# A change to a kernel

A Trainium2 kernel in raw Bass. Each change is traced through the code before it is run; then its result is given, and at the end why.

## The inputs

The reference program's inputs, by name, type and shape:

~~~text
x: float32 [6250, 96]
src: int32 [206250]
dst: int32 [206250]
edge_attr_96: float32 [206250, 96]
L0_gnn_W_self1: float32 [96, 96]
L0_gnn_W_neigh1: float32 [96, 96]
L0_gnn_W_pool: float32 [96, 96]
L0_gnn_b_pool: float32 [96]
L0_gnn_W_self2: float32 [96, 96]
L0_gnn_W_neigh2: float32 [96, 96]
L0_gnn_g1: float32 [96]
L0_gnn_beta1: float32 [96]
L0_gnn_g2: float32 [96]
L0_gnn_beta2: float32 [96]
L1_gnn_Wq: float32 [96, 96]
L1_gnn_bq: float32 [96]
L1_gnn_Wk: float32 [96, 96]
L1_gnn_bk: float32 [96]
L1_gnn_We: float32 [96, 96]
L1_gnn_be: float32 [96]
L1_gnn_Wv: float32 [96, 96]
L1_gnn_bv: float32 [96]
~~~

## The kernel

This version passes the check below. Parts that the changes do not touch are left out, as marked.

~~~python
import concourse.bass as bass
from concourse import mybir
from contextlib import ExitStack
F32 = mybir.dt.float32
BF16 = mybir.dt.bfloat16
I32 = mybir.dt.int32
ALU = mybir.AluOpType
ACT = mybir.ActivationFunctionType
AX = mybir.AxisListType
N, D, E = 6250, 96, 206250
H = 8
HD = D // H
P = 128
J = 4
GE = P * J
FULL = E // GE
TAIL = E - FULL * GE
R = 4
TURNS = -(-(FULL + 1) // R)
NG = TURNS * R
W = 64
NT = -(-N // P)
NFULL = N // P
NTAIL = N - NFULL * P
NP = NT * P
K7 = 7
KC = K7 * P
NK = NT // K7
# ... lines 29 to 34 stand in the diff
PAD_DST = -1
EC = 125
NEC = E // EC
EPS = 1e-5
AHEAD = 4
def build(nc, x, src, dst, src_m, src_t, dst_m, dst_t, prv_m, prv_t, nxt_m, nxt_t, edge_attr, Ws1, Wn1, Wp, bp, Ws2, Wn2,
          g1, be1, g2, be2, Wq, bq, Wk, bk, We, be, Wv, bv, out):
    ctx = ExitStack()
    with ctx:
        def sb(name, shape, dt=F32):
# ... lines 45 to 50 stand in the diff
        stage = sb("stage", [P, NT, 2 * D])
        xT = sb("xT", [DSUM, NP])
        acc = sb("acc", [P, 2, NP])
        qN = acc[:, 1, 0:NT * D].rearrange("p (t c) -> p t c", t=NT)
        dst_i = acc[:, 1, 0:NG * J].bitcast(I32)
        prv_i = acc[:, 1, NG * J:2 * NG * J].bitcast(I32)
        tmpE = acc[:, 1, 2 * NG * J:3 * NG * J].rearrange("p (g j) -> p g j", j=J)
        src_all = sb("src_all", [P, (NG + R) * J], I32)
# ... lines 59 to 61 left out
        idx = sb("idx", [P, R, J], I32)
        kvg = sb("kvg", [P, R, J, 2 * D])
        xg = kvg[:, :, :, 0:DSUM]
        S = sb("S", [P, R, 2 * J, W])
        baseB = S[:, 0, :, :].rearrange("p j w -> p (j w)")[:, 0:NG]
        keepC = sb("keepC", [D, 2, GE], BF16)
        scan = sb("scan", [D, 2, GE])
        scanE = sb("scanE", [P, 2, J, D])
        ea = sb("ea", [P, R, J, D])
        qwin = sb("qwin", [W, R, D])
        eaC = sb("eaC", [DSUM, 2, GE])
        xeC = eaC
        stC = scan[0:W, :, :]
        prod = sb("prod", [P, 2, J * D])
        sc = sb("sc", [P, 2, J * H])
        msg = sb("msg", [P, 2, J, DMSG])
# ... lines 78 to 84 stand in the diff
        w_self2 = sb("w_self2", [D, D])
        w_neigh2 = sb("w_neigh2", [D, D])
        w_pool = sb("w_pool", [DSUM, D])
        w_kv = sb("w_kv", [DSUM, 2 * D])
        w_q = sb("w_q", [DSUM, D])
        w_e = sb("w_e", [DSUM, D])
        gb = sb("gb", [D, 4])
        eps_col = sb("eps_col", [P, 1])
        ones_col = sb("ones_col", [P, 1])
        stats = sb("stats", [D, 2, NCH, 6])
        mv = sb("mv", [D, 2, 2])
        std = sb("std", [D, 2])
        rstd = sb("rstd", [D, 2])
        ga = sb("ga", [D, 2])
        sh = sb("sh", [D, 2])
        shs = sb("shs", [D, 1])
        small = keep[:, :, :].rearrange("p g j -> p (g j)").bitcast(F32)
        lnst = small[:, 0:K7 * 6].rearrange("p (k c) -> p k c", k=K7)
        lnmv = small[:, 64:64 + K7 * 2].rearrange("p (k c) -> p k c", k=K7)
# ... lines 104 to 109 stand in the diff
        spare = flat[:, 0:NG * J].rearrange("p (g j) -> p g j", j=J)
        nxt_i = flat[:, NG * J:2 * NG * J].bitcast(I32)
        flag_i = sb("flag_i", [1, 1], I32)
        ends_i = qwin[0:1, 0:3, :].rearrange("p r c -> p (r c)")[:, 0:2 * EC].rearrange(
            "p (a c) -> p a c", a=2).bitcast(I32)
        hpT = flat[0:D, 0:NP]
        kT, qT, vT = flat[0:D, 0:NP], acc[0:D, 1, :], xT[0:D, :]
# ... lines 117 to 120 left out
        bank = [ctx.enter_context(nc.psum_tensor(f"bank{k}", [P, 512], F32)) for k in range(8)]
        s_x, s_w, s_wb, s_gb = sem("s_x"), sem("s_w"), sem("s_wb"), sem("s_gb")
        s_src, s_dst, s_prv, s_nxt = sem("s_src"), sem("s_dst"), sem("s_prv"), sem("s_nxt")
        s_kvtab, s_out = sem("s_kvtab"), sem("s_out")
        s_gat = [sem(f"s_gat{r}") for r in range(R)]
        s_kvg = [sem(f"s_kvg{r}") for r in range(R)]
        s_ea = [sem(f"s_ea{r}") for r in range(R)]
        s_qw = [sem(f"s_qw{r}") for r in range(R)]
        s_tail = sem("s_tail")
# ... lines 130 to 136 stand in the diff
                                                              sem("s_bcp"), sem("s_max"), sem("s_acc"),
                                                              sem("s_accm"))
        s_deg, s_mean, s_lin, s_linc, s_bn, s_std = (sem("s_deg"), sem("s_mean"), sem("s_lin"), sem("s_linc"),
                                                     sem("s_bn"), sem("s_std"))
# ... lines 141 to 147 stand in the diff
        s_msg, s_agg, s_acc2 = sem("s_msg"), sem("s_agg"), sem("s_acc2")
        s_bad, s_flag, s_flag_c = sem("s_bad"), sem("s_flag"), sem("s_flag_c")
        s_ends, s_used, s_edge, s_made0 = sem("s_ends"), sem("s_used"), sem("s_edge"), sem("s_made0")
        s_hp, s_hpc = sem("s_hp"), sem("s_hpc")
        s_ends2, s_used2, s_edge2, s_made1, s_kqv, s_kqvc, s_mask = (
            sem("s_ends2"), sem("s_used2"), sem("s_edge2"), sem("s_made1"), sem("s_kqv"), sem("s_kqvc"),
            sem("s_mask"))
        s_eaT, s_eaTc, s_eE, s_kq, s_kqe, s_dot, s_dotc, s_w2, s_wd = (
            sem("s_eaT"), sem("s_eaTc"), sem("s_eE"), sem("s_kq"), sem("s_kqe"), sem("s_dot"), sem("s_dotc"),
            sem("s_w2"), sem("s_wd"))
        s_tick = sem("s_tick")
        s_wv, s_nz, s_hn, s_add, s_lst2, s_mv2, s_sd2, s_rs2, s_nb2, s_fin = (
            sem("s_wv"), sem("s_nz"), sem("s_hn"), sem("s_add"), sem("s_lst2"), sem("s_mv2"), sem("s_sd2"),
            sem("s_rs2"), sem("s_nb2"), sem("s_fin"))
        def ready(i, r):
            return i * R + (r + 1 + AHEAD)
        def freed(i, r, depth):
            return i * R + (r + 1 + AHEAD - depth)
        def landed(i, r, per_turn):
            return (i + r // R) * per_turn + per_turn
# ... lines 168 to 180 stand in the diff
            return eng.If(flag > 0)
        block = ctx.enter_context(nc.Block())
        @block.sync
        def _(sp):
            def edges(to, main, tail, done):
                n = tail.shape[0]
                sp.dma_start(to[:, 0:FULL * J], main).then_inc(done, 16)
                sp.dma_start(to[0:n // J, FULL * J:(FULL + 1) * J],
# ... lines 189 to 191 left out
            sp.wait_ge(s_pads, 1)
            edges(src_all, src_m, src_t, s_src)
            sp.wait_ge(s_pads, 2)
            edges(dst_i, dst_m, dst_t, s_dst)
            sp.wait_ge(s_pads, 3)
            edges(prv_i, prv_m, prv_t, s_prv)
            sp.wait_ge(s_pads, 4)
            edges(nxt_i, nxt_m, nxt_t, s_nxt)
            sp.wait_ge(s_zero, 1)
            sp.dma_start(xN[:, 0:NFULL, :], x[0:NFULL * P, :].rearrange("(t p) c -> p t c", p=P)).then_inc(s_x, 16)
            sp.dma_start(xN[0:NTAIL, NFULL, :], x[NFULL * P:N, :]).then_inc(s_x, 16)
# ... lines 203 to 208 left out
            with nc.allow_non_contiguous_dma(reason="four columns of 96 numbers"):
                for n, v in enumerate((g1, be1, g2, be2)):
                    sp.dma_start(gb[:, n:n + 1], v.rearrange("(c a) -> c a", a=1)).then_inc(s_gb, 16)
            def load_ends(c, done):
                for n, a in enumerate((src, dst)):
                    sp.dma_start(ends_i[:, n, :], a[bass.ds(c * EC, EC)].rearrange("(a c) -> a c", a=1)
                                 ).then_inc(done, 16)
            with irregular(sp):
# ... lines 217 to 222 stand in the diff
                for table, rows in ((kv_table, stage), (q_table, qN)):
                    sp.dma_start(table[bass.ds(i * KC, KC), :].rearrange("(t p) c -> p t c", p=P),
                                 rows[:, bass.ds(i * K7, K7), :]).then_inc(s_kvtab, 16)
            sp.wait_ge(s_kvtab, 32 * NK)
            ea_v = edge_attr[0:FULL * GE, :].rearrange("(g p j) c -> p g (j c)", p=P, j=J)
            def load_group(i, r, ea_src):
# ... lines 229 to 233 left out
                sp.dma_start(qwin[:, r, :], q_table[bass.ds(base, W), :]).then_inc(s_qw[r], 16)
# ... lines 235 to 239 left out
            def tail_load(g, r):
# ... lines 241 to 251 left out
                else:
                    sp.sem_inc(s_ea[r], 16)
# ... lines 254 to 260 left out
            def store(i, tiles):
                sp.wait_ge(s_fin, i * K7 + K7)
                sp.dma_start(out[bass.ds(i * KC, tiles * P), :].rearrange("(t p) c -> p t c", p=P),
                             xN[:, bass.ds(i * K7, tiles), :]).then_inc(s_out, 16)
# ... lines 265 to 267 left out
            sp.dma_start(out[NFULL * P:N, :], xN[0:NTAIL, NFULL, :]).then_inc(s_out, 16)
            sp.wait_ge(s_out, 16 * (NK + 1))
        @block.gpsimd
        def _(pool):
            pool.memset(xN[:, NFULL, :], 0.0).then_inc(s_zero, 1)
            pool.memset(ident[:, :], 0.0).then_inc(s_iden, 1)
# ... lines 274 to 282 left out
            pool.tensor_copy(identb[:, :], ident[:, :]).then_inc(s_iden, 1)
            def gathers(table, to, s_i, s_free, s_done):
                def gather(i, r):
                    pool.wait_ge(s_i, ready(i, r))
                    pool.sem_inc(s_tick, 1)
                    pool.wait_ge(s_free, freed(i, r, R))
                    pool.sem_inc(s_tick, 1)
                    some = 1 if isinstance(i, int) and i * R + r > FULL else J
                    for j in range(some):
                        pool.indirect_dma_start(
                            out=to[:, r, j, :], out_offset=None, in_=table,
                            in_offset=bass.IndirectOffsetOnAxis(ap=idx[:, r, j:j + 1], axis=0)
                        ).then_inc(s_done[r], 16 * J // some)
                with pool.Fori(0, TURNS - 1) as i:
                    for r in range(R):
                        gather(i, r)
                for r in range(R):
# ... lines 300 to 306 stand in the diff
                pool.sem_inc(s_tick, 1)
                pool.tensor_tensor(acc[0:D, 0, at], acc[0:D, 1, at], xT[0:D, at], ALU.add).then_inc(s_h, 1)
            pool.wait_ge(s_hN, NK)
            pool.memset(acc[:, 0, :], 0.0).then_inc(s_free0, 1)
            pool.wait_ge(s_kvtab, 32 * NK)
            gathers(kv_table, kvg, s_idx2, s_msg, s_kvg)
            with irregular(pool):
                pool.wait_ge(s_msg, NG + AHEAD)
# ... lines 315 to 325 left out
        def copy_indices(act, i, r, s_done, s_i):
            act.wait_ge(s_done[r % R], landed(i, r, 16 * J))
            act.copy(idx[:, r % R, :], src_all[:, bass.ds((i * R + (r + R)) * J, J)]).then_inc(s_i, 1)
        @block.scalar
# ... lines 330 to 341 stand in the diff
                    act.wait_ge(s_xe, ready(i, r))
                    act.wait_ge(s_scan, freed(i, r, 2))
                    act.copy(xeC[0:D, r % 2, :], bank[0][0:D, :])
                    act.copy(keepC[:, r % 2, :], bank[1][0:D, :]).then_inc(s_xec, 1)
                def back_copy(r):
                    act.wait_ge(s_back, ready(i, r))
                    act.wait_ge(s_max, freed(i, r, 2))
                    act.copy(scanE[:, r % 2, :, :],
                             bank[4 + r % 2][:, 0:J * D].rearrange("p (j c) -> p j c", j=J)).then_inc(s_bcp, 1)
                for r in steps:
                    if live(r):
                        front_copy(r)
# ... lines 354 to 368 stand in the diff
            def nodes(i, steps, live):
                def branch2(t):
                    o2 = acc[0:D, 1, bass.ds(t * KC, KC)]
                    act.activation(o2, o2, ACT.Identity, bias=shs[:, :], scale=ga[:, 1:2]).then_inc(s_u, 1)
                def transposed(t):
                    act.wait_ge(s_x1T, t + 1)
                    for h, (k0, k1) in enumerate(HALVES):
                        last = act.copy(xT[0:D, bass.ds(t * KC + k0 * P, (k1 - k0) * P)],
                                        bank[2 + h][0:D, 0:(k1 - k0) * P])
                    last.then_inc(s_x1c, 1)
# ... lines 379 to 385 left out
                def normalize(t):
                    act.wait_ge(s_mv, t + 1)
                    act.activation(lnr[:, :], lnmv[:, :, 1:2].rearrange("p t a -> p (t a)"), ACT.Sqrt,
                                   bias=eps_col[:, :]).then_inc(s_sd, 1)
                    act.wait_ge(s_nb, t + 1)
                    for k in range(K7):
                        last = act.activation(xN[:, bass.ds(t * K7 + k, 1), :].rearrange("p a c -> p (a c)"),
                                              bank[k // 4][:, (k % 4) * D:(k % 4 + 1) * D], ACT.Identity,
                                              bias=lnb[:, k:k + 1], scale=lnr[:, k:k + 1])
                    last.then_inc(s_x1, 1)
# ... lines 396 to 405 left out
            act.copy(idx[:, :, :].rearrange("p r j -> p (r j)"), src_all[:, 0:R * J]).then_inc(s_idx2, R + AHEAD)
            def turn2(i, steps, live):
                def T_copy(r):
                    act.wait_ge(s_T, ready(i, r))
# ... lines 410 to 424 left out
            with irregular(act):
                with act.Fori(0, NEC) as c:
                    act.wait_ge(s_eaT, c + 1)
                    act.copy(eaC[0:D, 0, 0:EC], bank[0][0:D, 0:EC]).then_inc(s_eaTc, 1)
                    act.wait_ge(s_dotc, c + 1)
                    act.activation(weight, weight, ACT.Exp).then_inc(s_w2, 1)
            def last_norm(i, steps, live):
# ... lines 432 to 439 left out
                if live(0):
                    wait_past(act, s_fin, i * K7)
                    act.wait_ge(s_mv2, i + 1)
                    act.activation(lnr[:, :],
                                   lnmv[:, :, 1:2].rearrange("p t a -> p (t a)"), ACT.Sqrt,
                                   bias=eps_col[:, :]).then_inc(s_sd2, 1)
            pipeline(act, last_norm, 1, NK, 1)
        @block.vector
        def _(dve):
            steps = [0]
            def step(ins):
                steps[0] += 1
                ins.then_inc(s_v, 1)
                dve.wait_ge(s_v, steps[0])
            for s in (s_S, s_scan, s_acc, s_accm, s_S2, s_p1, s_p2, s_p3, s_clip, s_msg, s_acc2):
                dve.sem_inc(s, AHEAD)
            pad = FULL * J
            dve.memset(src_all[:, pad:], 0).then_inc(s_pads, 1)
            dve.memset(dst_i[:, pad:], PAD_DST).then_inc(s_pads, 1)
# ... lines 459 to 464 stand in the diff
            dve.wait_ge(s_base, 1)
            dve.wait_ge(s_baseP, 1)
            step(dve.tensor_scalar(baseB[:, :], bank[7][:, 0:NG], float(N - W), 0.0, ALU.min, ALU.max))
            dve.tensor_copy(base_i[:, :], baseB[0:1, :]).then_inc(s_base, 1)
            step(dve.tensor_tensor(rel[:, :, 0, :], tmpE[:, :, :],
                                   baseB[:, :].unsqueeze(2).to_broadcast([P, NG, J]), ALU.subtract))
# ... lines 471 to 474 left out
            step(dve.tensor_tensor(spare, tmpE[:, :, :], nxt_i[:, :].rearrange("p (g j) -> p g j", j=J),
                                   ALU.not_equal))
            step(dve.scalar_tensor_tensor(out=spare, in0=rel[:, :, 0, :], scalar=1.0, in1=spare,
                                          op0=ALU.add, op1=ALU.mult))
            dve.tensor_scalar_add(rel[:, :, 1, :], spare, -1.0).then_inc(s_rel, 1)
            dve.wait_ge(s_rel, 1)
            step(dve.scalar_tensor_tensor(out=spare, in0=before, scalar=0.0, in1=tmpE[:, :, :], op0=ALU.add,
# ... lines 482 to 497 stand in the diff
                dve.wait_ge(s_used, freed(i, r, R))
                dve.tensor_tensor(S[:, r % R, 0:cols * J, :], iotaW[:, :].unsqueeze(1).to_broadcast([P, cols * J, W]),
# ... lines 500 to 506 stand in the diff
                def running_max(r):
                    dve.wait_ge(s_hpT, ready(i, r))
                    dve.wait_ge(s_back, freed(i, r, 2))
                    dve.wait_ge(s_scan, freed(i, r, 1))
                    dve.tensor_tensor_scan(out=scan[:, r % 2, :], data0=keepC[:, r % 2, :],
                                           data1=bank[2 + r % 2][0:D, :],
                                           initial=scan[:, (r + 1) % 2, GE - 1:GE], op0=ALU.mult,
                                           op1=ALU.max).then_inc(s_scan, 1)
                def add_window(r, rows, m, s_part, s_own):
                    base = dve.value_load(base_i[0:1, bass.ds(i * R + r, 1)], min_val=0, max_val=N - W)
                    dve.wait_ge(s_part, ready(i, r))
# ... lines 518 to 525 stand in the diff
                    if live(r):
# ... lines 527 to 533 stand in the diff
            with irregular(dve):
                with dve.Fori(0, NCH) as c:
                    dve.wait_ge(s_hp, c + 1)
                    dve.tensor_scalar_max(hpT[:, bass.ds(c * CH, CH)], bank[0][0:D, 0:CH], 0.0).then_inc(s_hpc, 1)
                dve.wait_ge(s_hpc, NCH)
                dve.sem_inc(s_used, 1)
                dve.memset(acc[0:DSUM, :, :], 0.0).then_inc(s_edge, 2)
                with dve.Fori(0, NEC) as c:
                    dve.wait_ge(s_ends, c * 32 + 32)
                    dve.sem_inc(s_tick, 1)
                    with dve.Fori(0, EC) as e:
# ... lines 545 to 547 left out
                        dve.sem_inc(s_tick, 1)
                        to_sum, to_max = acc[0:DSUM, 0, bass.ds(b, 1)], acc[0:D, 1, bass.ds(b, 1)]
                        dve.tensor_tensor(to_sum, to_sum, xT[:, bass.ds(a, 1)], ALU.add).then_inc(s_edge, 1)
                        dve.tensor_tensor(to_max, to_max, hpT[:, bass.ds(a, 1)], ALU.max).then_inc(s_edge, 1)
# ... lines 552 to 577 stand in the diff
            dve.sem_inc(s_bn, 1)
            dve.wait_ge(s_std, 1)
            dve.wait_ge(s_gb, 64)
            step(dve.reciprocal(rstd[:, :], std[:, :]))
            gv = gb[:, :].rearrange("p (m k) -> p m k", k=2)
            step(dve.tensor_tensor(ga[:, :], rstd[:, :], gv[:, :, 0], ALU.mult))
            step(dve.tensor_tensor(sh[:, :], ga[:, :], mv[:, :, 0], ALU.mult))
            step(dve.tensor_tensor(sh[:, :], gv[:, :, 1], sh[:, :], ALU.subtract))
            dve.tensor_tensor(shs[:, :], sh[:, 0:1], sh[:, 1:2], ALU.add).then_inc(s_z, 1)
            dve.wait_ge(s_wb, 160)
            step(dve.tensor_scalar_mul(w_q[:, :], w_q[:, :], float(HD) ** -0.5))
            def layer_norm_stats(i, source, s_st, s_m):
                dve.sem_inc(s_tick, 1)
# ... lines 591 to 593 left out
                dve.sem_inc(s_tick, 1)
                for k in range(K7):
                    last = dve.bn_aggr(lnmv[:, k, :], lnst[:, k, :])
                last.then_inc(s_m, 1)
            def layer_norm_scale(i, s_s, s_r, s_n):
                dve.wait_ge(s_s, i + 1)
                dve.reciprocal(lnr[:, :], lnr[:, :]).then_inc(s_r, 1)
                dve.wait_ge(s_r, i + 1)
                dve.scalar_tensor_tensor(out=lnb[:, :], in0=lnmv[:, :, 0:1].rearrange("p t a -> p (t a)"),
                                         scalar=-1.0, in1=lnr[:, :], op0=ALU.mult, op1=ALU.mult).then_inc(s_n, 1)
            def nodes(i, steps, live):
                def leaky(t):
                    o1, o2 = acc[0:D, 0, bass.ds(t * KC, KC)], acc[0:D, 1, bass.ds(t * KC, KC)]
                    dve.wait_ge(s_u, t + 1)
                    dve.scalar_tensor_tensor(out=o1, in0=o1, scalar=ga[:, 0:1], in1=o2, op0=ALU.mult,
                                             op1=ALU.add).then_inc(s_z, 1)
# ... lines 610 to 619 left out
                for r in steps:
# ... lines 621 to 625 left out
                                         s_lst, s_mv)
                    if live(r - 1):
                        layer_norm_scale(i + (r - 1), s_sd, s_rs, s_nb)
# ... lines 629 to 635 stand in the diff
                    at = bass.ds(c * CH, CH)
                    dve.wait_ge(s_kqv, c + 1)
                    for n, to in enumerate((kT, qT, vT)):
                        last = dve.tensor_copy(to[:, at], bank[n][0:D, 0:CH])
                    last.then_inc(s_kqvc, 1)
                dve.wait_ge(s_kqvc, NCH)
                dve.memset(msgs[D:DMSG, 0:EC], 1.0)
                dve.sem_inc(s_used2, 1)
                dve.memset(acc[0:DMSG, 0, :], 0.0).then_inc(s_edge2, 1)
                dve.wait_ge(s_edge2, 1)
                with dve.Fori(0, NEC) as c:
                    dve.wait_ge(s_ends2, c * 48 + 48)
                    dve.sem_inc(s_tick, 1)
                    with dve.Fori(0, EC) as e:
                        a, b = (dve.value_load(ends_i[0:1, n, bass.ds(e, 1)], min_val=0, max_val=N - 1)
                                for n in range(2))
                        dve.tensor_tensor(kq[:, bass.ds(e, 1)], kT[:, bass.ds(a, 1)], qT[:, bass.ds(b, 1)],
                                          ALU.mult).then_inc(s_kq, 1)
# ... lines 654 to 656 left out
                    dve.tensor_tensor(kq, kq, bank[1][0:D, 0:EC], ALU.mult).then_inc(s_kqe, 1)
# ... lines 658 to 661 left out
                    dve.tensor_tensor(weighted, vE, weight, ALU.mult).then_inc(s_wd, 1)
                    dve.wait_ge(s_wd, c + 1)
                    dve.sem_inc(s_tick, 1)
                    with dve.Fori(0, EC) as e:
                        b = dve.value_load(ends_i[0:1, 1, bass.ds(e, 1)], min_val=0, max_val=N - 1)
                        dve.wait_ge(s_edge2, c * EC + e + 1)
                        dve.sem_inc(s_tick, 1)
                        to = acc[0:DMSG, 0, bass.ds(b, 1)]
                        dve.tensor_tensor(to, to, weighted[:, bass.ds(e, 1)], ALU.add).then_inc(s_edge2, 1)
                    dve.sem_inc(s_used2, 1)
                dve.wait_ge(s_edge2, E + 1)
                dve.sem_inc(s_made1, 1)
# ... lines 674 to 728 left out
            def last_norm(i, steps, live):
                if live(0):
# ... lines 731 to 737 left out
                    for k0, k1, rows in parts:
                        last = dve.tensor_scalar_add(nz[:, k0:k1, :], rows[:, :, D:DMSG], 1e-6)
                    last.then_inc(s_nz, 1)
                    dve.wait_ge(s_nz, i * 2 + 1)
                    dve.reciprocal(nz[:, :, :], nz[:, :, :]).then_inc(s_nz, 1)
                    dve.wait_ge(s_nz, i * 2 + 2)
                    wait_past(dve, s_add, i)
                    for k0, k1, rows in parts:
                        dve.tensor_tensor(hn[:, k0:k1, :].rearrange("p k (h d) -> p k h d", d=HD),
                                          rows[:, :, 0:D].rearrange("p k (h d) -> p k h d", d=HD),
                                          nz[:, k0:k1, :].unsqueeze(3).to_broadcast([P, k1 - k0, H, HD]),
                                          ALU.mult).then_inc(s_hn, 1)
                    dve.wait_ge(s_hn, i * 2 + 2)
                    dve.tensor_tensor(xN[:, own, :], xN[:, own, :], hn[:, :, :], ALU.add).then_inc(s_add, 1)
                if live(-1):
                    layer_norm_scale(i - 1, s_sd2, s_rs2, s_nb2)
                if live(0):
                    dve.wait_ge(s_add, i + 1)
                    wait_past(dve, s_mv2, i)
                    layer_norm_stats(i, lambda k: xN[:, bass.ds(i * K7 + k, 1), :].rearrange("p a c -> p (a c)"),
                                     s_lst2, s_mv2)
            pipeline(dve, last_norm, 1, NK, 1)
        @block.tensor
        def _(pe):
            for s in (s_xe, s_hpT, s_sum, s_back, s_max, s_T, s_EQ, s_agg):
                pe.sem_inc(s, AHEAD)
# ... lines 764 to 778 stand in the diff
                    pe.wait_ge(s_gat[r], landed(i, r, 16 * J))
                    pe.wait_ge(s_xec, freed(i, r, 1))
                    for j in range(J):
                        pe.transpose(bank[0][0:D, j:GE:J], xg[:, r, j, 0:D], ident[:, :])
                    for j in range(J):
                        last = pe.matmul(bank[1][0:D, j:GE:J],
                                         keep[:, bass.ds(i * R + r, 1), j].to_broadcast([P, D]), identb[:, :],
                                         start=True, stop=True)
                    last.then_inc(s_xe, 1)
                def pool_layer(r):
                    b = r % 2
                    pe.wait_ge(s_xec, ready(i, r))
                    pe.wait_ge(s_scan, freed(i, r, 2))
                    pe.matmul(bank[2 + b][0:D, :], w_pool[:, :], xeC[:, b, :], start=True,
                              stop=True).then_inc(s_hpT, 1)
# ... lines 794 to 799 stand in the diff
                    last.then_inc(s_sum, 1)
                def back(r):
                    b = r % 2
                    pe.wait_ge(s_scan, ready(i, r))
                    pe.wait_ge(s_bcp, freed(i, r, 2))
                    for j in range(J):
                        last = pe.transpose(bank[4 + b][:, j * D:(j + 1) * D], scan[:, b, j:GE:J], ident[0:D, 0:D])
                    last.then_inc(s_back, 1)
                def ends(r):
                    b = r % 2
                    pe.wait_ge(s_bcp, ready(i, r))
                    pe.wait_ge(s_accm, freed(i, r, 1))
                    for j in range(J):
                        last = pe.matmul(bank[7][0:D, 0:W], scanE[:, b, j, :], S[:, r % R, J + j, :],
                                         start=j == 0, stop=j == J - 1)
                    last.then_inc(s_max, 1)
                for r in steps:
# ... lines 817 to 820 left out
                    if live(r - 3):
                        ends(r - 3)
                    if live(r):
# ... lines 824 to 830 stand in the diff
                with pe.Fori(0, NCH) as c:
                    pe.matmul(bank[0][0:D, 0:CH], w_pool[:, :], xT[:, bass.ds(c * CH, CH)], start=True,
                              stop=True).then_inc(s_hp, 1)
# ... lines 834 to 857 stand in the diff
                    wait_past(pe, s_x1, i - 1)
                    for k in range(K7):
                        at = ((i - 1) * K7 + k) * P
                        last = pe.transpose(bank[k // 4][:, (k % 4) * D:(k % 4 + 1) * D], acc[0:D, 0, at:at + P],
                                            ident[0:D, 0:D])
                    last.then_inc(s_hN, 1)
                t = i - 2
                if t >= 0:
                    pe.wait_ge(s_x1, t + 1)
                    wait_past(pe, s_x1c, t)
                    for k in range(K7):
                        last = pe.transpose(bank[2 + k // 4][0:D, (k % 4) * P:(k % 4 + 1) * P],
                                            xN[:, t * K7 + k, :], ident[:, :])
                    last.then_inc(s_x1T, 1)
                    pe.wait_ge(s_x1c, t + 1)
                    for k in range(K7):
                        before, turn = (k - 4, t) if k >= 4 else (k + 4 if k < 3 else 3, t - 1)
                        if turn >= 0:
                            if before % 2:
                                pe.wait_ge(s_kvA, turn * 3 + before // 2 + 1)
                            else:
                                pe.wait_ge(s_kvD, turn * 4 + before // 2 + 1)
# ... lines 880 to 883 left out
            pe.wait_ge(s_kvA, 3 * NK)
            pe.wait_ge(s_kvD, 4 * NK)
            def turn2(i, steps, live):
                def transposes(r):
# ... lines 888 to 890 left out
                    pe.wait_ge(s_S2, ready(i, r))
                    for j in range(J):
                        pe.transpose(bank[0][0:D, j * P:(j + 1) * P], ea[:, r, j, :], ident[:, :])
                    for j in range(J):
                        last = pe.transpose(bank[1][0:W, j * P:(j + 1) * P], S[:, r % R, j, :], ident[:, :])
                    last.then_inc(s_T, 1)
                def expand(r):
                    b = r % 2
                    pe.wait_ge(s_tc, ready(i, r))
# ... lines 900 to 904 left out
                    for j in range(J):
                        last = pe.matmul(bank[4 + b][:, j * D:(j + 1) * D], stC[:, b, j * P:(j + 1) * P],
                                         qwin[:, r % R, :], start=True, stop=True)
                    last.then_inc(s_EQ, 1)
                def aggregate(r):
# ... lines 910 to 912 left out
                    for j in range(J):
                        last = pe.matmul(bank[6 + b][0:DMSG, 0:W], msg[:, b, j, :], S[:, r % R, j, :],
# ... lines 915 to 925 left out
            with irregular(pe):
                with pe.Fori(0, NCH) as c:
                    at = bass.ds(c * CH, CH)
                    for n, w in enumerate((w_kv[:, 0:D], w_q[:, :], w_kv[:, D:2 * D])):
                        last = pe.matmul(bank[n][0:D, 0:CH], w, xT[:, at], start=True, stop=True)
# ... lines 931 to 942 left out
            for i in range(NK):
                wait_past(pe, s_hn, i * 2)
                for k in range(K7):
                    at = (i * K7 + k) * P
                    last = pe.transpose(bank[k // 4][:, (k % 4) * DMSG:(k % 4 + 1) * DMSG], acc[0:DMSG, 0, at:at + P],
# ... lines 948 to 975 left out
~~~

## The check

Each version is built for the chip and then run in the instruction-level simulator with its race detector on. The run must end, and the outputs must be finite and agree with the reference within bounds. A version can fail by a data race, a semaphore race, a deadlock, NaN or inf, wrong values, a read of memory that it has not written, or a refusal by the build. The simulator fills memory that was never written with NaN and refuses most reads of bytes that still belong to an earlier tile. The race detector takes semaphore waits and drains, with what follows from them, as order. Queue order serves between TensorE's matmuls and transposes, except in the row-tile case below; on another engine it does not order a compute instruction's write after an earlier compute instruction's read, whatever the distance. It also counts as data races, when nothing orders them, two engines on one PSUM bank and 32-partition quadrant, reads included; two matmuls from different row tiles of one tiling mode into one bank and quadrant; and two Pool instructions in which different Q7 cores both read or both write the same 16 partitions, the cores being counted from each operand's start partition. A wait on an engine's compute instruction covers its earlier compute instructions. Most reads of SBUF or PSUM bytes last written under another tensor's name are refused, padding included.

## Change 1, to the kernel above

~~~diff
--- before.py
+++ after.py
@@ -29,6 +29,8 @@
 NCH = 14
 CH = NP // NCH
 LAST = N - (NCH - 1) * CH
+TRANS = 3
+XTURNS = -(-NT // (TRANS * R))
 HALVES = ((0, 4), (4, K7))
 DSUM = D + 1
 DMSG = D + H
@@ -45,6 +47,7 @@
             return ctx.enter_context(nc.sbuf_tensor(name, shape, dt))
         def sem(name):
             return ctx.enter_context(nc.semaphore(name))
+        counts_row = nc.dram_tensor("counts_row", (NP,), F32, kind="Internal").ap()
         kv_table = nc.dram_tensor("kv_table", (NP, 2 * D), F32, kind="Internal").ap()
         q_table = nc.dram_tensor("q_table", (NP, D), F32, kind="Internal").ap()
         xN = sb("xN", [P, NT, D])
@@ -78,7 +81,6 @@
         ident = sb("ident", [P, P])
         identb = sb("identb", [P, P], BF16)
         first_row = sb("first_row", [P, P])
-        last_row = sb("last_row", [DSUM, D])
         iotaW = sb("iotaW", [P, W])
         w_self1 = sb("w_self1", [D, D])
         w_neigh1 = sb("w_neigh1", [D, D])
@@ -104,6 +106,8 @@
         lnr = small[:, 192:192 + K7]
         lnb = small[:, 256:256 + K7]
         nz = small[:, 320:320 + K7 * H].rearrange("p (k h) -> p k h", k=K7)
+        counts = small[:, 64:64 + NT]
+        countsB = stage[:, :, :].rearrange("p t c -> p (t c)")[0:D, 0:NP]
         hn = prod[:, :, :].rearrange("p b c -> p (b c)")[:, 0:K7 * D].rearrange("p (k c) -> p k c", k=K7)
         flat = stage[:, :, :].rearrange("p t c -> p (t c)")
         bad = sb("bad", [P, 2])
@@ -130,7 +134,7 @@
         s_zero, s_pads, s_iden = sem("s_zero"), sem("s_pads"), sem("s_iden")
         s_v = sem("s_v")
         s_base, s_baseP, s_rel = sem("s_base"), sem("s_baseP"), sem("s_rel")
-        s_xT_p, s_xT_c, s_ones = sem("s_xT_p"), sem("s_xT_c"), sem("s_ones")
+        s_ones = sem("s_ones")
         s_idx, s_free0, s_S, s_xe, s_xec, s_hpT = (sem("s_idx"), sem("s_free0"), sem("s_S"), sem("s_xe"),
                                                    sem("s_xec"), sem("s_hpT"))
         s_sum, s_scan, s_back, s_bcp, s_max, s_acc, s_accm = (sem("s_sum"), sem("s_scan"), sem("s_back"),
@@ -141,7 +145,7 @@
         s_stat, s_u, s_z, s_hN, s_lst, s_mv, s_sd, s_rs, s_nb, s_x1 = (
             sem("s_stat"), sem("s_u"), sem("s_z"), sem("s_hN"), sem("s_lst"), sem("s_mv"), sem("s_sd"), sem("s_rs"),
             sem("s_nb"), sem("s_x1"))
-        s_h = sem("s_h")
+        s_h, s_row = sem("s_h"), sem("s_row")
         s_x1T, s_x1c, s_kv, s_kvD, s_kvA = sem("s_x1T"), sem("s_x1c"), sem("s_kv"), sem("s_kvD"), sem("s_kvA")
         s_idx2, s_S2, s_T, s_tc, s_EQ = sem("s_idx2"), sem("s_S2"), sem("s_T"), sem("s_tc"), sem("s_EQ")
         s_p1, s_p2, s_p3, s_clip, s_exp = sem("s_p1"), sem("s_p2"), sem("s_p3"), sem("s_clip"), sem("s_exp")
@@ -168,13 +172,16 @@
         def wait_past(eng, s, value):
             if not (isinstance(value, int) and value <= 0):
                 eng.wait_ge(s, value)
-        def pipeline(eng, turn, lag, turns=TURNS, per=R):
-            peel = -(-lag // per)
+        def pipeline(eng, turn, lag, turns=TURNS, per=R, peel=0):
+            peel = max(peel, -(-lag // per))
             for p in range(peel):
                 turn(p, range(per), lambda r: p * per + r >= 0)
             with eng.Fori(peel, turns) as i:
                 turn(i, range(per), lambda r: True)
             turn(turns, range(lag), lambda r: r < 0)
+        def own_tiles(i, r):
+            g = i * R + r if isinstance(i, int) else NG
+            return range(min(g * TRANS, NT), min((g + 1) * TRANS, NT))
         def irregular(eng):
             eng.wait_ge(s_flag_c, 1)
             flag = eng.value_load(flag_i[0:1, 0:1], min_val=0, max_val=2 * E)
@@ -217,6 +224,13 @@
                 with sp.Fori(0, NEC) as c:
                     sp.wait_ge(s_used, c + 1)
                     load_ends(c, s_ends)
+            sp.wait_ge(s_deg, 1)
+            sp.dma_start(counts, acc[D:DSUM, 0, :].rearrange("a (p t) -> (a p) t", t=NT)).then_inc(s_row, 16)
+            sp.wait_ge(s_deg, 2)
+            sp.dma_start(counts_row.rearrange("(p t) -> p t", t=NT), counts).then_inc(s_row, 16)
+            sp.wait_ge(s_row, 32)
+            sp.dma_start(countsB, counts_row.rearrange("(a n) -> a n", a=1).to_broadcast([D, NP])
+                         ).then_inc(s_row, 16)
             with sp.Fori(0, NK) as i:
                 sp.wait_ge(s_kvD, i * 4 + 4)
                 sp.wait_ge(s_kvA, i * 3 + 3)
@@ -300,7 +314,6 @@
                     gather(TURNS - 1, r)
             pool.wait_ge(s_ones, 1)
             gathers(x, kvg[:, :, :, 0:D], s_idx, s_sum, s_gat)
-            pool.wait_ge(s_xT_c, NT)
             with pool.Fori(0, NK) as i:
                 at = bass.ds(i * KC, KC)
                 pool.wait_ge(s_z, i * 2 + 3)
@@ -330,12 +343,15 @@
         def _(act):
             for s in (s_xec, s_bcp, s_tc, s_exp):
                 act.sem_inc(s, AHEAD)
+            act.wait_ge(s_pads, 1)
+            act.copy(idx[:, 0, :], src_all[:, FULL * J + J:FULL * J + 2 * J])
             act.wait_ge(s_src, 48)
             act.copy(idx[:, :, :].rearrange("p r j -> p (r j)"), src_all[:, 0:R * J]).then_inc(s_idx, R + AHEAD)
-            with act.Fori(0, NK) as i:
-                for k in range(K7):
-                    act.wait_ge(s_xT_p, i * K7 + (k + 1))
-                    act.copy(xT[0:D, bass.ds((i * K7 + k) * P, P)], bank[k][0:D, 0:P]).then_inc(s_xT_c, 1)
+            act.wait_ge(s_ones, 2)
+            act.copy(xT[D:DSUM, :], ones_col[D:DSUM, :].to_broadcast([1, NP]))
+            act.copy(eaC[D:DSUM, :, :].rearrange("p b e -> p (b e)"), ones_col[D:DSUM, :].to_broadcast([1, 2 * GE]))
+            act.wait_ge(s_bad, 1)
+            act.copy(acc[:, 1, NP // 2:NP], acc[:, 0, NP // 2:NP]).then_inc(s_free0, 1)
             def turn1(i, steps, live):
                 def front_copy(r):
                     copy_indices(act, i, r, s_gat, s_idx)
@@ -354,15 +370,15 @@
                     if live(r - 2):
                         back_copy(r - 2)
             pipeline(act, turn1, 2)
-            def linear(i, steps, live):
-                for r in steps:
-                    if live(r - 1):
-                        c = i * 2 + (r - 1)
-                        act.wait_ge(s_lin, c + 1)
-                        for m in range(2):
-                            last = act.copy(acc[0:D, m, bass.ds(c * CH, CH)], bank[2 + 2 * m + (r - 1) % 2][0:D, 0:CH])
-                        last.then_inc(s_linc, 1)
-            pipeline(act, linear, 1, NCH // 2, 2)
+            def linear(m, first):
+                def chunk(i, steps, live):
+                    for r in steps:
+                        c = i * 2 + r
+                        act.wait_ge(s_lin, c + (first + 1))
+                        act.copy(acc[0:D, m, bass.ds(c * CH, CH)], bank[r % 2][0:D, 0:CH]).then_inc(s_linc, 1)
+                return chunk
+            pipeline(act, linear(1, 0), 0, NCH // 2, 2)
+            pipeline(act, linear(0, NCH), 0, NCH // 2, 2)
             act.wait_ge(s_bn, 1)
             act.activation(std[:, :], mv[:, :, 1], ACT.Sqrt, bias=eps_col[0:D, :]).then_inc(s_std, 1)
             act.wait_ge(s_z, 1)
@@ -459,6 +475,9 @@
             dve.memset(prv_i[:, pad:], PAD_DST - 1).then_inc(s_pads, 1)
             dve.memset(nxt_i[:, pad:], PAD_DST - 1).then_inc(s_pads, 1)
             dve.memset(kvg[:, :, :, D:DSUM], 1.0).then_inc(s_ones, 1)
+            dve.memset(ones_col[:, :], 1.0).then_inc(s_ones, 1)
+            dve.memset(eps_col[:, :], EPS)
+            dve.memset(scan[:, 1, GE - 1:GE], 0.0)
             dve.memset(acc[:, 0, :], 0.0).then_inc(s_free0, 1)
             dve.wait_ge(s_dst, 48)
             dve.tensor_copy(tmpE[:, :, :], dst_i[:, :].rearrange("p (g j) -> p g j", j=J)).then_inc(s_base, 1)
@@ -482,16 +501,8 @@
                                           op1=ALU.is_gt, accum_out=bad[:, 0:1]))
             step(dve.tensor_scalar(spare, rel[:, :, 0, :], float(W - 1), 0.0, ALU.is_gt, ALU.add,
                                    accum_out=bad[:, 1:2]))
-            step(dve.tensor_tensor(bad[:, 0:1], bad[:, 0:1], bad[:, 1:2], ALU.add))
-            dve.memset(acc[:, 1, :], 0.0).then_inc(s_free0, 1)
-            dve.memset(scan[:, 1, GE - 1:GE], 0.0)
-            dve.memset(xT[D:DSUM, :], 1.0)
-            dve.memset(eaC[D:DSUM, :, :], 1.0)
-            dve.memset(last_row[0:D, :], 0.0)
-            dve.memset(last_row[D:DSUM, :], 1.0)
-            dve.memset(eps_col[:, :], EPS)
-            step(dve.memset(ones_col[:, :], 1.0))
-            dve.sem_inc(s_bad, 1)
+            dve.tensor_tensor(bad[:, 0:1], bad[:, 0:1], bad[:, 1:2], ALU.add).then_inc(s_bad, 1)
+            dve.memset(acc[:, 1, 0:NP // 2], 0.0).then_inc(s_free0, 1)
             dve.wait_ge(s_flag, 1)
             dve.tensor_copy(flag_i[:, :], bank[7][0:1, 0:1]).then_inc(s_flag_c, 1)
             def one_hot(i, r, cols, s_used, s_made):
@@ -500,7 +511,7 @@
                                   rel[:, bass.ds(i * R + r, 1), 0:cols, :].rearrange("p a b j -> p (a b j)")
                                   .unsqueeze(2).to_broadcast([P, cols * J, W]),
                                   ALU.is_equal).then_inc(s_made, 1)
-            dve.wait_ge(s_free0, 2)
+            dve.wait_ge(s_free0, 3)
             dve.wait_ge(s_iden, 6)
             dve.wait_ge(s_base, 2)
             def turn1(i, steps, live):
@@ -518,8 +529,14 @@
                     dve.wait_ge(s_own, freed(i, r, 1))
                     a = acc[0:rows, m, bass.ds(base, W)]
                     dve.tensor_tensor(a, a, bank[6 + m][0:rows, 0:W], ALU.add).then_inc(s_own, 1)
+                def features(i, r):
+                    tiles = own_tiles(i, r)
+                    if len(tiles):
+                        dve.wait_ge(s_sum, ready(i, r))
+                        dve.tensor_copy(xT[0:D, tiles[0] * P:(tiles[-1] + 1) * P], bank[6][0:D, W:W + len(tiles) * P])
                 for r in steps:
                     if live(r - 1):
+                        features(i, r - 1)
                         add_window(r - 1, DSUM, 0, s_sum, s_acc)
                     if live(r - 4):
                         add_window(r - 4, D, 1, s_max, s_accm)
@@ -527,7 +544,7 @@
                         one_hot(i, r, 2, s_max, s_S)
                     if live(r - 2):
                         running_max(r - 2)
-            pipeline(dve, turn1, 4)
+            pipeline(dve, turn1, 4, peel=XTURNS + 1)
             dve.wait_ge(s_acc, NG + AHEAD)
             dve.wait_ge(s_accm, NG + AHEAD)
             dve.wait_ge(s_scan, NG + AHEAD)
@@ -552,26 +569,28 @@
                     dve.sem_inc(s_used, 1)
                 dve.wait_ge(s_edge, 2 * E + 2)
                 dve.sem_inc(s_made0, 1)
-            def linear(i, steps, live):
-                for r in steps:
-                    if live(r):
-                        c, b = i * 2 + r, r % 2
-                        dve.wait_ge(s_deg, c + 1)
-                        dve.tensor_scalar_max(scan[:, b, 0:CH], bank[b][0:D, 0:CH], 1.0).then_inc(s_mean, 1)
-                        dve.wait_ge(s_mean, c * 3 + 1)
-                        dve.reciprocal(scan[:, b, 0:CH], scan[:, b, 0:CH]).then_inc(s_mean, 1)
-                        dve.wait_ge(s_mean, c * 3 + 2)
-                        a = acc[0:D, 0, bass.ds(c * CH, CH)]
-                        dve.tensor_tensor(a, a, scan[:, b, 0:CH], ALU.mult).then_inc(s_mean, 1)
-                    if live(r - 2):
-                        c = i * 2 + (r - 2)
-                        cols = LAST if isinstance(c, int) and c == NCH - 1 else CH
-                        dve.wait_ge(s_linc, c + 1)
-                        dve.sem_inc(s_tick, 1)
-                        for m in range(2):
+            dve.sem_inc(s_deg, 1)
+            dve.wait_ge(s_row, 16)
+            step(dve.tensor_scalar_max(counts, counts, 1.0))
+            dve.reciprocal(counts, counts).then_inc(s_deg, 1)
+            def linear(m, first):
+                def chunk(i, steps, live):
+                    for r in steps:
+                        if m == 0 and live(r):
+                            c = i * 2 + r
+                            a = acc[0:D, 0, bass.ds(c * CH, CH)]
+                            dve.tensor_tensor(a, a, countsB[:, bass.ds(c * CH, CH)], ALU.mult).then_inc(s_mean, 1)
+                        if live(r - 2):
+                            c = i * 2 + (r - 2)
+                            cols = LAST if isinstance(c, int) and c == NCH - 1 else CH
+                            dve.wait_ge(s_linc, c + (first + 1))
+                            dve.sem_inc(s_tick, 1)
                             dve.bn_stats(stats[:, m, bass.ds(c, 1), :].rearrange("p a c -> p (a c)"),
                                          acc[0:D, m, bass.ds(c * CH, cols)]).then_inc(s_stat, 1)
-            pipeline(dve, linear, 2, NCH // 2, 2)
+                return chunk
+            pipeline(dve, linear(1, 0), 2, NCH // 2, 2)
+            dve.wait_ge(s_row, 48)
+            pipeline(dve, linear(0, NCH), 2, NCH // 2, 2)
             dve.wait_ge(s_stat, 2 * NCH)
             for m in range(2):
                 step(dve.bn_aggr(mv[:, m, :], stats[:, m, :, :].rearrange("p n c -> p (n c)")))
@@ -629,7 +648,7 @@
                     if live(r - 2):
                         copies(i + (r - 2))
             pipeline(dve, nodes, 2, NK, 1)
-            dve.wait_ge(s_free0, 3)
+            dve.wait_ge(s_free0, 4)
             def general_attention(dve):
                 dve.wait_ge(s_kvtab, 32 * NK)
                 with dve.Fori(0, NCH) as c:
@@ -764,15 +783,10 @@
             pe.wait_ge(s_iden, 6)
             pe.wait_ge(s_base, 1)
             pe.matmul(bank[7][:, 0:NG], first_row[:, :], tmpE[:, :, 0], start=True, stop=True).then_inc(s_baseP, 1)
-            pe.wait_ge(s_x, 32)
-            for i in range(NK):
-                for k in range(K7):
-                    wait_past(pe, s_xT_c, (i - 1) * K7 + k + 1)
-                    pe.transpose(bank[k][0:D, 0:P], xN[:, i * K7 + k, :], ident[:, :]).then_inc(s_xT_p, 1)
             pe.wait_ge(s_bad, 1)
             pe.matmul(bank[7][0:1, 0:1], bad[:, 0:1], ones_col[:, :], start=True, stop=True).then_inc(s_flag, 1)
+            pe.wait_ge(s_x, 32)
             pe.wait_ge(s_wb, 160)
-            pe.wait_ge(s_xT_c, NT)
             pe.wait_ge(s_rel, 1)
             def turn1(i, steps, live):
                 def front(r):
@@ -794,6 +808,8 @@
                 def sums(r):
                     pe.wait_ge(s_S, ready(i, r))
                     pe.wait_ge(s_acc, freed(i, r, 1))
+                    for n, t in enumerate(own_tiles(i, r)):
+                        pe.transpose(bank[6][0:D, W + n * P:W + (n + 1) * P], xN[:, t, :], ident[:, :])
                     for j in range(J):
                         last = pe.matmul(bank[6][0:DSUM, 0:W], xg[:, r, j, :], S[:, r % R, j, :],
                                          start=j == 0, stop=j == J - 1)
@@ -824,7 +840,7 @@
                         sums(r)
                     if live(r - 2):
                         back(r - 2)
-            pipeline(pe, turn1, 3)
+            pipeline(pe, turn1, 3, peel=XTURNS)
             pe.wait_ge(s_acc, NG + AHEAD)
             pe.wait_ge(s_accm, NG + AHEAD)
             with irregular(pe):
@@ -834,24 +850,20 @@
                     pe.wait_ge(s_hpc, c + 1)
                 pe.wait_ge(s_made0, 1)
             pe.wait_ge(s_w, 64)
-            def linear(i, steps, live):
-                for r in steps:
-                    if live(r):
-                        c, b = i * 2 + r, r % 2
-                        wait_past(pe, s_mean, (c - 2) * 3 + 1)
-                        pe.matmul(bank[b][0:D, 0:CH], last_row[:, :], acc[0:DSUM, 0, bass.ds(c * CH, CH)],
-                                  start=True, stop=True).then_inc(s_deg, 1)
-                    if live(r - 1):
-                        c, b = i * 2 + (r - 1), (r - 1) % 2
+            def linear(m, first, ws, wn):
+                def chunk(i, steps, live):
+                    for r in steps:
+                        c = i * 2 + r
                         at = bass.ds(c * CH, CH)
-                        pe.wait_ge(s_mean, c * 3 + 3)
-                        wait_past(pe, s_linc, c - 1)
-                        for m, (ws, wn) in enumerate(((w_self1, w_neigh1), (w_self2, w_neigh2))):
-                            o = bank[2 + 2 * m + b][0:D, 0:CH]
-                            pe.matmul(o, ws[:, :], xT[0:D, at], start=True, stop=False)
-                            last = pe.matmul(o, wn[:, :], acc[0:D, m, at], start=False, stop=True)
-                        last.then_inc(s_lin, 1)
-            pipeline(pe, linear, 1, NCH // 2, 2)
+                        if m == 0:
+                            pe.wait_ge(s_mean, c + 1)
+                        wait_past(pe, s_linc, c + (first - 1))
+                        o = bank[r % 2][0:D, 0:CH]
+                        pe.matmul(o, ws[:, :], xT[0:D, at], start=True, stop=False)
+                        pe.matmul(o, wn[:, :], acc[0:D, m, at], start=False, stop=True).then_inc(s_lin, 1)
+                return chunk
+            pipeline(pe, linear(1, 0, w_self2, w_neigh2), 0, NCH // 2, 2, peel=1)
+            pipeline(pe, linear(0, NCH, w_self1, w_neigh1), 0, NCH // 2, 2)
             for i in range(NK + 2):
                 if 1 <= i <= NK:
                     pe.wait_ge(s_h, i)
~~~

### Trace

1. The hunks in order.
 - Constants `TRANS = 3`, `XTURNS`; new DRAM tensor `counts_row`; `last_row` removed.
 - Views `counts` (in `keep`) and `countsB` (in `stage`).
 - Semaphores `s_xT_p`, `s_xT_c` removed, `s_row` added.
 - `pipeline` gains `peel`; `own_tiles` is new.
 - SP: three DMAs for the degree row, on `s_deg` and `s_row`.
 - Pool: the `s_xT_c` wait goes.
 - ACT: an early copy into `idx[:, 0, :]`; ones into row 96 of `xT` and `eaC`; half of `acc[:, 1]` zeroed; `linear` run once per m.
 - DVE: memsets moved, `s_bad` attached to an instruction, `s_free0` targets 3 and 4, `features`, counts, new `linear`.
 - PE: transposes of `xN` moved into `sums` (bank 6), `linear` on banks 0 and 1.

2. Sizes: NT = 49, NP = 6272, FULL = 402, TURNS = 101, NG = 404, CH = 448, NCH = 14, XTURNS = ceil(49/12) = 5. `own_tiles` for g = 0 gives tiles 0..2, for g = 15 tiles 45..47, for g = 16 tile 48 alone, from g = 17 nothing. Does every tile fall in a peeled turn? PE runs `sums(r)` with int i for g = 0..19. DVE runs `features(i, r - 1)` in turns 0..5, g = 0..22. A register i gives g = NG, an empty range, as does int i = 101. All 49 tiles are covered on both sides.

3. Bank 6: the columns reach 64 + 384 = 448, inside 512. Does the `start=j == 0` matmul damage the transposes? By the Trainium skill's page on PSUM, a first matmul clears the bank's written bits, not data; the transposes precede it, and DVE then only reads. Accumulation stays in columns 0:64 and begins after them.

4. Can PE overwrite bank 6 while `features` reads? PE does `wait_ge(s_acc, freed(i, r, 1))`: for g = 0 that is 4 (the AHEAD), for g = 1 it is 5, set by group 0's `add_window`, which follows `features` on DVE. That wait covers the copy. `features` itself waits `s_sum` at `ready(i, r)`, which comes after the transposes. `xN` is loaded by `s_x` 32, its padding zeroed before through `s_zero`.

5. `xT[0:D]` is written by DVE under its own name up to 49*128 = 6272. PE reads it after `s_acc` NG + AHEAD. Pool reads it after `s_z`, a DVE increment later in that queue. The removed `s_xT_c` waits lose nothing.

6. Row 96: `act.wait_ge(s_ones, 2)` needs both DVE increments, the second on `ones_col`. `ones_col[D:DSUM]` starts at partition 96, as do the outputs. PE reads `eaC` only after `s_xec`, incremented later by ACT, so both rows are complete. Moved memsets of `eps_col` and `scan[:, 1, GE - 1:GE]` precede many `step` waits, so the first `initial=` read is ordered.

7. The `acc[:, 1]` split is at 3136. DVE clears 0:3136, which holds `dst_i` (0:1616) and most of `prv_i` (1616:3232). ACT fills 3136:6272 from zeroed `acc[:, 0]`; `tmpE` is at 3232:4848. Is `tmpE` still read? `s_bad` rises on the `bad` add, after stepped DVE uses; PE's read of `tmpE` was awaited by `dve.wait_ge(s_baseP, 1)`. `wait_ge(s_free0, 3)` needs DVE's two increments and ACT's one; Pool's memset is the fourth, far later behind `s_hN`. DVE cannot write `acc[:, 0]` before ACT has read it.

8. The flag matmul now waits `s_bad`, which is on the completing add; `ones_col` is earlier on DVE and therefore covered. Lines reading `keep` and `spare` partly stand left out; the printed steps end before `s_bad`.

9. The early ACT copy reads `src_all` columns 1612:1616, padded by the memset before `s_pads` 1; the tail DMA writes 1608:1612. Disjoint. It writes `idx[:, 0, :]`, then ACT overwrites all of `idx` after `s_src` 48, with no wait on the first copy. Is that a race? It is one engine writing twice, with no reader between. The check names a write after an earlier read as unordered in a queue; this pair is write after write. ScalarE's queue is strict FIFO by the Trainium skill's PSUM page, though issue order alone is not completion. The suspicion stays as a small residue: Pool reads `idx` only after the second write's `s_idx`, and the first writes zeros.

10. Degree row. DVE passes `s_acc`, `s_accm` and `s_scan` at their ends, then `sem_inc(s_deg, 1)`, so row 96 of `acc` is final. The first DMA takes `"a (p t) -> (a p) t"`: 128 runs of 49 floats inside partition 96, ending at 6272, inside the row. Is its leading dim legal, being a step of 49 inside one partition? The skill's DMA page warns of later dims that step partitions and of runs past the row; neither occurs, but a leading step below a row is not described. In flat addressing the bytes are the right ones. Destination `counts` is `keep` columns 64:113 of 808; PE's last `keep` read lies behind `s_xe`, `s_xec`, `s_hpT`, `s_scan`.

11. `s_row`: 16 after DMA one; DVE waits 16, clamps with `step`, takes the reciprocal, which raises `s_deg` to 2; SP then issues DMA two, waits 32, issues DMA three; DVE waits 48. The three are serial, so no wait is met by a mixture. `counts_row` is fully written before its read. `countsB` is [96, 6272] in `stage` (9408 floats per partition); earlier `spare` and `hpT` uses end before, and later stage writers follow `s_z`. `lnmv` overlaps `counts`, but its writes come after `s_row` 48.

12. `linear` counts. PE m = 1: c = 0, 1 peeled with values -1, 0 skipped; c = 2 waits `s_linc` 1; c = 13 waits 12. m = 0: c = 0 waits 13, which is m = 1 chunk 12 out of bank 0; c = 13 waits 26. ACT waits `s_lin` 1..14, then 15..28. DVE m = 0 raises `s_mean` c + 1, which PE awaits. Its trailing turn takes c = 12, 13 with LAST = 426; `s_stat` reaches 28 = 2 * NCH.

13. Could DVE m = 0 stall PE and ACT? DVE finishes m = 1 statistics first, needing only `s_linc` 14, then `s_row` 48 from SP, which waits on nothing later. No cycle. Banks 0 and 1 were released by ACT's `s_xec` copies long before, through `s_accm`.

14. No certain fault was found. The riskiest new access is the transposes beside the window sums in bank 6, closed by `pe.wait_ge(s_acc, freed(i, r, 1))`. Residual doubts are the repeated ACT write to `idx` and the one-partition source of the first degree DMA. The forecast is a pass.

Verdict before the run: it passes the check (chance of passing: 75 in 100).

### Result

The version was refused by the build.

~~~text
AssertionError: Cannot rearrange SBTensorHandle or PSumTensorHandle across different partitions
  line 986, in kernel: build(nc, *args)
  line 190, in build: @block.sync
  line 228, in _: sp.dma_start(counts, acc[D:DSUM, 0, :].rearrange("a (p t) -> (a p) t", t=NT)).then_inc(s_row, 16)
~~~

## Trying a fix

The build stops at line 228, the first degree DMA that the change added. `acc[D:DSUM, 0, :]` is one SBUF partition holding NP = 128 * 49 = 6272 numbers. The rearrangement `"a (p t) -> (a p) t"` merges the split part p with the partition dimension a, so 128 leading steps would lie inside partition 96. That is the rearrangement "across different partitions" which the message refuses. Step 10 doubted this source but let it stand on its flat byte order. The repair must spread the row over 128 partitions without such an SBUF view. `counts_row` in DRAM can be split freely, so the raw row goes there first and returns as [128, 49]. That adds one DMA to `s_row`: the DVE waits become 32 and 64. The other printed SBUF rearrangements keep the partition dimension apart.

~~~diff
--- before.py
+++ after.py
@@ -226,8 +226,10 @@
                     load_ends(c, s_ends)
             sp.wait_ge(s_deg, 1)
-            sp.dma_start(counts, acc[D:DSUM, 0, :].rearrange("a (p t) -> (a p) t", t=NT)).then_inc(s_row, 16)
+            sp.dma_start(counts_row.rearrange("(a n) -> a n", a=1), acc[D:DSUM, 0, :]).then_inc(s_row, 16)
+            sp.wait_ge(s_row, 16)
+            sp.dma_start(counts, counts_row.rearrange("(p t) -> p t", t=NT)).then_inc(s_row, 16)
             sp.wait_ge(s_deg, 2)
             sp.dma_start(counts_row.rearrange("(p t) -> p t", t=NT), counts).then_inc(s_row, 16)
-            sp.wait_ge(s_row, 32)
+            sp.wait_ge(s_row, 48)
             sp.dma_start(countsB, counts_row.rearrange("(a n) -> a n", a=1).to_broadcast([D, NP])
                          ).then_inc(s_row, 16)
@@ -571,5 +573,5 @@
                 dve.sem_inc(s_made0, 1)
             dve.sem_inc(s_deg, 1)
-            dve.wait_ge(s_row, 16)
+            dve.wait_ge(s_row, 32)
             step(dve.tensor_scalar_max(counts, counts, 1.0))
             dve.reciprocal(counts, counts).then_inc(s_deg, 1)
@@ -590,5 +592,5 @@
                 return chunk
             pipeline(dve, linear(1, 0), 2, NCH // 2, 2)
-            dve.wait_ge(s_row, 48)
+            dve.wait_ge(s_row, 64)
             pipeline(dve, linear(0, NCH), 2, NCH // 2, 2)
             dve.wait_ge(s_stat, 2 * NCH)
~~~

The SBUF source now keeps its shape [1, 6272], and only DRAM views are split. The four DMAs are serial: 16 admits the read of `counts_row`, 32 admits DVE, `s_deg` 2 admits the second write of `counts_row`, 48 admits the broadcast, and 64 admits its use. The rewrite therefore follows the earlier read. The main risk is a second fault that the refusal hid, such as the repeated ACT write to `idx`; a pass remains likelier. Chance of passing: 77 in 100.

The patched version failed with a data race.

~~~text
RaceCondition: Single-core race (core 0)
WRITE(idx) without proper synchronization with prior op WRITE(idx) which is Activation instruction #1, but this WRITE is only synchronized with Activation instructions through #0.
Prior Instruction I-788 : ACT TensorCopy wait:S[s_pads]>=1 out=[dt.int32@idx_set:[[16, 128], [1, 4]]] in=[dt.int32@src_all_set+1612:[[1632, 128], [1, 4]]] 
Current Instruction I-790 : ACT TensorCopy out=[dt.int32@idx_set:[[16, 128], [1, 16]]] in=[dt.int32@src_all_set:[[1632, 128], [1, 16]]]  update:S[s_idx]+=8
~~~

### A second try, on top of the first

The first try's fault is gone: the build ends, and a race that it hid now shows. The prior instruction I-788 is the added ACT copy into `idx[:, 0, :]`, which reads `src_all` from 402 * 4 + 4 = 1612. The current one, I-790, is ACT's copy into all 16 columns of `idx`, with `s_idx` += 8 = R + AHEAD. Both write columns 0 to 3. Between them stands only `act.wait_ge(s_src, 48)`, which says nothing of I-788, and ScalarE's queue order does not order the two writes. Step 9 saw the pair but left it a residue. The repair must make I-790 wait on I-788 with `s_idx` still at 8 afterwards. I-788 raises it by 1, ACT waits for 1, and I-790 adds 7. Pool's first wait on `s_idx` is for 5, so the early 1 admits nothing.

~~~diff
--- before.py
+++ after.py
@@ -347,7 +347,8 @@
                 act.sem_inc(s, AHEAD)
             act.wait_ge(s_pads, 1)
-            act.copy(idx[:, 0, :], src_all[:, FULL * J + J:FULL * J + 2 * J])
+            act.copy(idx[:, 0, :], src_all[:, FULL * J + J:FULL * J + 2 * J]).then_inc(s_idx, 1)
+            act.wait_ge(s_idx, 1)
             act.wait_ge(s_src, 48)
-            act.copy(idx[:, :, :].rearrange("p r j -> p (r j)"), src_all[:, 0:R * J]).then_inc(s_idx, R + AHEAD)
+            act.copy(idx[:, :, :].rearrange("p r j -> p (r j)"), src_all[:, 0:R * J]).then_inc(s_idx, R + AHEAD - 1)
             act.wait_ge(s_ones, 2)
             act.copy(xT[D:DSUM, :], ones_col[D:DSUM, :].to_broadcast([1, NP]))
~~~

The second write of `idx` now follows a wait on the first one's completion. The total of `s_idx` stays 1 + 7 = 8, so every `ready(i, r)` target keeps its meaning, and its own 7 is ordered after the wait for 1. The copy keeps its early place. The race came early in the run, so the window transposes, the `acc` split and the degree DMAs may still hide a fault; recounting their waits found none. Chance of passing: 77 in 100.

The patched version passed the check.

The pass confirms both patches together: the degree row goes through `counts_row` in DRAM, and the two writes of `idx` are ordered; the patched version was not run on a chip. Both faults are cured for the check. The price is one more DMA in series and an ACT wait on its early copy. "The repair must make I-790 wait on I-788" is too strong: another destination for the early copy would also end the overlap.

## Why change 1 failed

On an `SBTensorHandle` or `PSumTensorHandle`, as in this raw Bass kernel, the builder refuses a rearrangement that merges the partition axis with a free axis; that the axis has size 1 does not exempt it. The Trainium skill's SBUF page has a related rule for compute engines: partitions come from dim 0 alone, stepping exactly one row. Before the change, the degree row reached other partitions through a matmul with `last_row`.

The second fault falls under the check's rule: waits and drains count as order, and ScalarE's queue order does not. Before the change, `idx` had no earlier ACT write.

On a chip. The build refuses this version, so no program exists and nothing reaches a chip.

The trace in hindsight. Step 10 went wrong. It asked "Is its leading dim legal, being a step of 49 inside one partition?" and closed with "In flat addressing the bytes are the right ones." The order of the bytes does not decide whether an SBUF view may be built. Step 14 named this source as a residual doubt but still forecast a pass.

Step 9 also went wrong. It set the write-after-write pair apart from the check's words about a write after an earlier read, and kept it as "a small residue". Between compute instructions of one engine outside TensorE the check takes only waits and drains, with what follows from them, as order, so the absence of a reader between the writes and the strict FIFO queue do not help. The step had itself noted that "issue order alone is not completion". The first run that got past the build stopped on this pair.

The sizes in step 2 and the counts of `linear` in step 12 recount correctly, and the patched version keeps them. The serial order of step 11 stays too, with one more DMA in it.

To carry over. When a change adds a `rearrange` on a view of an `SBTensorHandle` or `PSumTensorHandle`, as raw Bass has them, check that the partition axis stays alone as dim 0; merging it with a free axis is refused by the builder even when it has size 1. When it adds a second write of the same bytes on one engine other than TensorE, look for a wait or a drain that orders the two, even if nothing reads them in between.
